# A change to a kernel

A Trainium2 kernel in raw Bass. Each change is traced through the code before it is run; then its result is given, and at the end why.

## The inputs

From the reference program:

~~~python
kernel_name = 'mk_gnn_ffn_d4_gnn_r32_202eb6'
~~~

The reference program's inputs, by name, type and shape:

~~~text
x: float32 [3125, 256]
src: int32 [50000]
dst: int32 [50000]
L0_gnn_W: float32 [256, 256]
L0_gnn_att_src: float32 [4, 64]
L0_gnn_att_dst: float32 [4, 64]
L0_gnn_bias: float32 [256]
L0_ffn_router_w: float32 [8, 256]
L0_ffn_w1: float32 [8, 256, 256]
L0_ffn_b1: float32 [8, 256]
L0_ffn_w2: float32 [8, 256, 256]
L0_ffn_b2: float32 [8, 256]
L1_gnn_W1: float32 [256, 256]
L1_gnn_a1_src: float32 [4, 64]
L1_gnn_a1_dst: float32 [4, 64]
L1_gnn_W2: float32 [256, 256]
L1_gnn_a2_src: float32 [1, 256]
L1_gnn_a2_dst: float32 [1, 256]
L1_ffn_U_i: float32 [256, 256]
L1_ffn_V_i: float32 [256, 256]
L1_ffn_b_i: float32 [256]
L1_ffn_U_f: float32 [256, 256]
L1_ffn_V_f: float32 [256, 256]
L1_ffn_b_f: float32 [256]
L1_ffn_U_c: float32 [256, 256]
L1_ffn_V_c: float32 [256, 256]
L1_ffn_b_c: float32 [256]
L1_ffn_U_o: float32 [256, 256]
L1_ffn_V_o: float32 [256, 256]
L1_ffn_b_o: float32 [256]
L2_gnn_W1: float32 [256, 256]
L2_gnn_b1: float32 [256]
L2_gnn_W2: float32 [256, 256]
L2_gnn_b2: float32 [256]
L2_gnn_W3: float32 [256, 256]
L2_gnn_b3: float32 [256]
L2_ffn_Wr: float32 [256, 8]
L2_ffn_br: float32 [8]
L2_ffn_ln_g: float32 [8, 256]
L2_ffn_ln_b: float32 [8, 256]
L2_ffn_W1: float32 [8, 256, 1024]
L2_ffn_b1: float32 [8, 1024]
L2_ffn_W2: float32 [8, 1024, 256]
L2_ffn_b2: float32 [8, 256]
L3_gnn_W: float32 [256, 256]
L3_ffn_Wg: float32 [256, 8]
L3_ffn_bg: float32 [8]
L3_ffn_W1: float32 [8, 256, 512]
L3_ffn_b1: float32 [8, 512]
L3_ffn_W2: float32 [8, 512, 256]
L3_ffn_b2: float32 [8, 256]
~~~

## The kernel

This version passes the check below. Parts that the changes do not touch are left out, as marked.

~~~python
import concourse.bass as bass
from concourse import mybir
from contextlib import ExitStack, contextmanager
N, E, D = 3125, 50000, 256
P, T = 125, 25
NN = N * N
HUGE = 1.0e30
CAP = 3.0e38
TOL = 2.0 ** -18
EPS = 1e-5
class Unit:
    def __init__(self, sem):
        self.sem, self.count, self.queue = sem, 0, []
class Program:
    NAMES = ("tensor", "vector", "scalar", "gpsimd", "sync")
    def __init__(self, nc, tag, lanes):
        self.nc = nc
        self.units = {n: Unit(nc.alloc_semaphore(f"{tag}_{n}")) for n in self.NAMES}
        self.lanes = [[nc.alloc_semaphore(f"{tag}_dma{i}"), 0] for i in range(lanes)]
    def add(self, name, fn, waits):
        u = self.units[name]
        u.count += 1
        u.queue.append((fn, [w for w in waits if w is not None], u.sem, 1))
        return (u.sem, u.count)
    def pe(self, fn, *waits):
        return self.add("tensor", fn, waits)
    def ve(self, fn, *waits):
        return self.add("vector", fn, waits)
    def se(self, fn, *waits):
        return self.add("scalar", fn, waits)
    def ge(self, fn, *waits):
        return self.add("gpsimd", fn, waits)
    def dma(self, lane, fn, *waits, by="sync"):
        at = self.lanes[lane]
        at[1] += 16
        self.units[by].queue.append((fn, [w for w in waits if w is not None], at[0], 16))
        return (at[0], at[1])
    def hold(self, name, *waits):
        self.units[name].queue.append((None, [w for w in waits if w is not None], None, 0))
    def flush(self):
        nc = self.nc
        with nc.Block() as block:
            for name in self.NAMES:
                queue, self.units[name].queue = self.units[name].queue, []
                def body(e, queue=queue):
                    passed = {}
                    if not queue:
                        e.nop()
                    for fn, waits, sem, by in queue:
                        for s, v in waits:
                            if passed.get(s.num, 0) < v:
                                e.wait_ge(s, v)
                                passed[s.num] = v
                        if fn is not None:
                            fn(e).then_inc(sem, by)
                block_of(block, name)(body)
    def numbers(self):
        nums = [u.sem.num for u in self.units.values()] + [s.num for s, _ in self.lanes]
        assert max(nums) - min(nums) + 1 == len(nums)
        return range(min(nums), max(nums) + 1)
    def rewind(self):
        for u in self.units.values():
            u.count = 0
        for lane in self.lanes:
            lane[1] = 0
def block_of(block, name):
    return {"tensor": block.tensor, "vector": block.vector, "scalar": block.scalar,
            "gpsimd": block.gpsimd, "sync": block.sync}[name]
class Ring:
    def __init__(self, items):
        self.items, self.free, self.at = list(items), [None] * len(items), -1
    def take(self):
        self.at = (self.at + 1) % len(self.items)
        return self.items[self.at], self.free[self.at], self.at
    def give(self, i, mark):
        self.free[i] = mark
def program(nc, a, upto=99, start=0):
    f32, bf16, i32 = mybir.dt.float32, mybir.dt.bfloat16, mybir.dt.int32
    ALU = mybir.AluOpType
    ACT = mybir.ActivationFunctionType
    AX = mybir.AxisListType
    p = Program(nc, "m", 24)
    q = Program(nc, "r", 1)
    top = ExitStack()
    names = [0]
    def sb(ctx, shape, dt=f32):
        names[0] += 1
        return ctx.enter_context(nc.sbuf_tensor(f"sb{names[0]}", shape, dt))
    @contextmanager
    def phase():
        with ExitStack() as ctx:
            yield ctx
            p.flush()
    A1 = nc.dram_tensor("adj", (NN + 128, 1), f32).ap()
    NEG = nc.dram_tensor("neg", (T, P, N), bf16).ap()
    ROWS = [nc.dram_tensor(f"rows{i}", (T * 4, P), f32).ap() for i in range(3)]
    KD = nc.dram_tensor("keys", (P, 400), f32).ap()
    adj = A1[0:NN, :].rearrange("(t p i) o -> t p (i o)", p=P, i=N)
    with top:
        PS = top.enter_context(nc.psum_tensor("ps", [128, 8, 512], f32))
        X = sb(top, [P, T, D])
        ident = sb(top, [128, 128])
        ones = sb(top, [128, 128])
        epsc = sb(top, [128, 1])
        deg = sb(top, [P, T])
        dis0 = sb(top, [P, T])
        dis1 = sb(top, [P, T])
        def bank(i, n=512, rows=128):
            return PS[0:rows, i, 0:n]
        def layernorm(ctx, src, dst, *waits):
            st = sb(ctx, [P, T, 6])
            mv = sb(ctx, [P, T, 2])
            rs = sb(ctx, [P, T, 2])
            for t in range(T):
                m = p.ve(lambda e, t=t: e.bn_stats(st[:, t, :], src[:, t, :]), *waits)
            for t in range(T):
                m = p.ve(lambda e, t=t: e.bn_aggr(mv[:, t, :], st[:, t, :]), m)
            m = p.se(lambda e: e.activation(rs[:, :, 0], mv[:, :, 1], ACT.Sqrt, bias=epsc[0:P, :]), m)
            m = p.ve(lambda e: e.reciprocal(rs[:, :, 1], rs[:, :, 0]), m)
            marks = []
            for t in range(T):
                marks.append(p.ve(lambda e, t=t: e.tensor_scalar(
                    dst[:, t, :], src[:, t, :], mv[:, t, 0:1], rs[:, t, 1:2], ALU.subtract, ALU.mult), m))
            return marks
        turn = [0]
        def evacuate(out, src, *marks):
            turn[0] += 1
            if turn[0] % 2:
                return p.se(lambda e: e.activation(out, src, ACT.Copy), *marks)
            return p.ve(lambda e: e.tensor_copy(out, src), *marks)
        def transposed(src, dst, marks, banks):
            out = []
            for g in range(7):
                ts = range(4 * g, min(4 * g + 4, T))
                both = []
                for h in range(2):
                    b, free, i = banks.take()
                    def go(e, ts=ts, h=h, b=b):
                        for n, t in enumerate(ts):
                            r = e.transpose(PS[:, b, n * P:n * P + P],
                                            src[:, t, h * 128:h * 128 + 128], ident[0:P, 0:P])
                        return r
                    m = p.pe(go, free, marks[ts[-1]])
                    n = len(ts) * P
                    m = evacuate(dst[:, h, 500 * g:500 * g + n], bank(b, n), m)
                    banks.give(i, m)
                    both.append(m)
                out.append(both)
            return out
        def rows_gemm(XT, W, marks, banks, sink, *waits):
            for t0 in range(0, T, 2):
                ts = range(t0, min(t0 + 2, T))
                b, free, i = banks.take()
                def go(e, ts=ts, b=b):
                    for n, t in enumerate(ts):
                        for k in range(2):
                            r = e.matmul(PS[0:P, b, n * D:n * D + D], XT[:, k, t * P:t * P + P],
                                         W[:, k, :], start=k == 0, stop=k == 1)
                    return r
                m = p.pe(go, free, *marks[ts[-1] // 4], *marks[ts[0] // 4], *waits)
                banks.give(i, sink(b, ts, m))
        def small_gemm(XT, W, n, marks, b, free, *waits):
            def go(e):
                for t in range(T):
                    for k in range(2):
                        r = e.matmul(PS[0:P, b, t * n:t * n + n], XT[:, k, t * P:t * P + P],
                                     W[:, k, :], start=k == 0, stop=k == 1)
                return r
            return p.pe(go, free, *[m for ms in marks for m in ms], *waits)
        def broadcast_row(ap, parts):
            return ap.unsqueeze(0).broadcast_to([parts, ap.shape[0]])
        with phase() as ctx:
            z = p.ge(lambda e: e.memset(ident[:, :], 0.0))
            p.ge(lambda e: e.affine_select(out=ident[:, :], in_=ident[:, :], compare_op=ALU.not_equal,
                                           fill=1.0, base=0, pattern=[[-1, 128]], channel_multiplier=1), z)
            p.ge(lambda e: e.memset(ones[:, :], 1.0))
            p.ge(lambda e: e.memset(epsc[:, :], EPS))
            p.hold("sync", p.dma(0, lambda e: e.dma_start(X[:, :, :], a["x"].rearrange("(t p) d -> p t d", p=P))))
        def edges(ctx):
            C, G = 400, 40
            se_, de = sb(ctx, [P, C], i32), sb(ctx, [P, C], i32)
            key = sb(ctx, [P, C])
            R = sb(ctx, [P, P, G])
            Q = sb(ctx, [P, G, P])
            low = sb(ctx, [P, P])
            cnt = sb(ctx, [P, C])
            dup = sb(ctx, [P, C])
            spare = sb(ctx, [P, 1])
            idx = sb(ctx, [P, C], i32)
            zero = sb(ctx, [P, N])
            z = p.ve(lambda e: e.memset(zero[:, :], 0.0))
            for t in range(T):
                zd = p.dma(3, lambda e, t=t: e.dma_start(adj[t], zero[:, :]), z)
            zd = p.dma(3, lambda e: e.dma_start(A1[NN:NN + 125, :], zero[:, 0:1]), z)
            l1 = p.dma(1, lambda e: e.dma_start(se_[:, :], a["src"].rearrange("(p c) -> p c", p=P)))
            l2 = p.dma(2, lambda e: e.dma_start(de[:, :], a["dst"].rearrange("(p c) -> p c", p=P)))
            m1 = p.ge(lambda e: e.memset(low[:, :], 1.0))
            m1 = p.ge(lambda e: e.affine_select(out=low[:, :], in_=low[:, :], compare_op=ALU.is_gt, fill=0.0,
                                                base=0, pattern=[[-1, P]], channel_multiplier=1), m1)
            m2 = p.ge(lambda e: e.iota(spare[:, :], [[0, 1]], base=NN, channel_multiplier=1,
                                       allow_small_or_imprecise_dtypes=True))
            k0 = p.ve(lambda e: e.scalar_tensor_tensor(key[:, :], se_[:, :], float(N), de[:, :],
                                                       ALU.mult, ALU.add), l1, l2)
            kd = p.dma(4, lambda e: e.dma_start(KD, key[:, :]), k0)
            flat = KD.rearrange("p c -> (p c)").unsqueeze(0).broadcast_to([P, P * C])\
                .rearrange("q (f c) -> q f c", c=C)
            read, done = None, None
            for g in range(C // G):
                s = slice(g * G, g * G + G)
                ld = p.dma(5, lambda e, s=s: e.dma_start(R[:, :, :], flat[:, :, s]), kd, read)
                m = p.ve(lambda e, s=s: e.tensor_tensor(
                    Q[:, :, :], R[:, :, :].rearrange("p f c -> p c f"),
                    key[:, s].unsqueeze(2).broadcast_to([P, G, P]), ALU.is_equal), ld, done)
                read = m
                m = p.ve(lambda e, s=s: e.tensor_reduce(cnt[:, s], Q[:, :, :], AX.X, ALU.add), m)
                m = p.ve(lambda e, s=s: e.tensor_tensor(
                    Q[:, :, :], Q[:, :, :], low[:, :].unsqueeze(1).broadcast_to([P, G, P]), ALU.mult), m, m1)
                m = p.ve(lambda e, s=s: e.tensor_reduce(dup[:, s], Q[:, :, :], AX.X, ALU.max), m)
                done = m
            m = p.ve(lambda e: e.tensor_scalar(zero[:, 0:C], key[:, :], spare[:, 0:1], None, ALU.subtract),
                     m, m2, zd)
            m = p.ve(lambda e: e.tensor_scalar(dup[:, :], dup[:, :], -1.0, 1.0, ALU.mult, ALU.add), m)
            m = p.ve(lambda e: e.tensor_tensor(zero[:, 0:C], zero[:, 0:C], dup[:, :], ALU.mult), m)
            m = p.ve(lambda e: e.tensor_scalar(idx[:, :], zero[:, 0:C], spare[:, 0:1], None, ALU.add), m)
            last = zd
            for c in range(C):
                last = p.dma(23, lambda e, c=c: e.indirect_dma_start(
                    A1, bass.IndirectOffsetOnAxis(idx[:, c:c + 1], 0), cnt[:, c:c + 1], None,
                    compute_op=ALU.add), m, last, by="gpsimd")
            p.hold("gpsimd", last)
        with phase() as ctx:
            edges(ctx)
        with phase() as ctx:
            tiles = Ring([sb(ctx, [P, T, P]) for _ in range(2)])
            outs = Ring([sb(ctx, [P, N], bf16) for _ in range(2)])
            banks = Ring(range(8))
            cols = A1[0:NN, :].rearrange("(t p i) o -> p t (i o)", p=P, i=N)
            dp = sb(ctx, [P, T, 7])
            z = p.ve(lambda e: e.memset(dp[:, :, :], 0.0))
            for bk in range(T):
                tile, free, i = tiles.take()
                ld = p.dma(1 + i, lambda e, tile=tile, bk=bk: e.dma_start(
                    tile[:, :, :], cols[:, :, bk * P:bk * P + P]), free)
                o, ofree, oi = outs.take()
                for g in range(7):
                    js = range(4 * g, min(4 * g + 4, T))
                    b, bfree, bi = banks.take()
                    def go(e, js=js, b=b, tile=tile):
                        for n, j in enumerate(js):
                            r = e.transpose(PS[0:P, b, n * P:n * P + P], tile[:, j, :], ident[0:P, 0:P])
                        return r
                    n = len(js) * P
                    last = p.pe(go, ld, bfree)
                    m = p.ve(lambda e, b=b, n=n, g=g, bk=bk: e.tensor_reduce(
                        dp[:, bk, g:g + 1], bank(b, n, P), AX.X, ALU.add), last, z)
                    m = p.ve(lambda e, b=b, n=n, g=g, o=o: e.tensor_scalar(
                        o[:, 500 * g:500 * g + n], bank(b, n, P), 0.0, -HUGE, ALU.is_equal, ALU.mult),
                        ofree)
                    banks.give(bi, m)
                tiles.give(i, last)
                outs.give(oi, p.dma(3 + oi, lambda e, o=o, bk=bk: e.dma_start(NEG[bk], o[:, :]), m, by="scalar"))
            p.hold("scalar", *outs.free)
            m = p.ve(lambda e: e.tensor_reduce(deg[:, :], dp[:, :, :], AX.X, ALU.add), m)
            tmp = sb(ctx, [P, T, 3])
            m1 = p.ve(lambda e: e.tensor_scalar(tmp[:, :, 0], deg[:, :], 1.0, None, ALU.add), m)
            m1 = p.se(lambda e: e.activation(tmp[:, :, 0], tmp[:, :, 0], ACT.Sqrt), m1)
            m1 = p.ve(lambda e: e.reciprocal(dis0[:, :], tmp[:, :, 0]), m1)
            m1 = p.ve(lambda e: e.tensor_scalar(tmp[:, :, 1], deg[:, :], 1.0, None, ALU.max), m1)
            m1 = p.se(lambda e: e.activation(tmp[:, :, 1], tmp[:, :, 1], ACT.Sqrt), m1)
            m1 = p.ve(lambda e: e.reciprocal(tmp[:, :, 1], tmp[:, :, 1]), m1)
            m1 = p.ve(lambda e: e.tensor_scalar(tmp[:, :, 2], deg[:, :], 0.0, None, ALU.is_gt), m1)
            p.ve(lambda e: e.tensor_tensor(dis1[:, :], tmp[:, :, 1], tmp[:, :, 2], ALU.mult), m1)
        def to_rows(ctx, cols, n, ROW, bank_i, lane, *waits):
            k = T * n
            tmp = sb(ctx, [k, P])
            flat = cols.rearrange("p t n -> p (t n)")
            m = p.pe(lambda e: e.transpose(PS[0:k, bank_i, 0:P], flat, ident[0:P, 0:P]), *waits)
            m = p.se(lambda e: e.activation(tmp[:, :], PS[0:k, bank_i, 0:P], ACT.Copy), m)
            return p.dma(lane, lambda e: e.dma_start(ROW[0:k, :], tmp[:, :]), m)
        def from_row(row, ROW, n, h, lane, *waits):
            src = ROW[0:T * n, :].rearrange("(t n) i -> n t i", n=n)[h]
            return p.dma(lane, lambda e: e.dma_start(
                row[:, :].rearrange("p (t i) -> p t i", i=P),
                src.unsqueeze(0).broadcast_to([P, T, P])), *waits)
        def attention(ctx, H, C, HA, SD, loops, finish):
            M = sb(ctx, [P, T, H])
            c1 = sb(ctx, [P, T, H])
            c2 = sb(ctx, [P, T, H])
            s2 = sb(ctx, [P, T, H])
            s8 = sb(ctx, [P, T, H])
            sc = sb(ctx, [P, T, H])
            with ExitStack() as c:
                SR = [sb(c, [P, N]) for _ in range(H)]
                negs = Ring([sb(c, [P, N], bf16) for _ in range(3)])
                junk = Ring([sb(c, [P, N], bf16) for _ in range(2)])
                notI = sb(c, [P, P])
                ni = p.ve(lambda e: e.tensor_scalar(notI[:, :], ident[0:P, 0:P], -1.0, 1.0, ALU.mult, ALU.add))
                m = p.ve(lambda e: e.tensor_copy(sc[:, :, :], SD[:, :, 0:H]))
                m = to_rows(c, sc[:, :, :], H, ROWS[0], 0, 11, m)
                marks = [from_row(SR[h], ROWS[0], H, h, 12 + h, m) for h in range(H)]
                for b in range(T):
                    neg, free, i = negs.take()
                    ld = p.dma(1 + i, lambda e, neg=neg, b=b: e.dma_start(neg[:, :], NEG[b]), free)
                    if loops:
                        ld = p.ve(lambda e, neg=neg, b=b: e.tensor_tensor(
                            neg[:, b * P:b * P + P], neg[:, b * P:b * P + P], notI[:, :], ALU.mult), ld, ni)
                    for h in range(H):
                        j, jfree, ji = junk.take()
                        m = p.ve(lambda e, j=j, neg=neg, h=h, b=b: e.tensor_tensor_reduce(
                            out=j[:, :], in0=neg[:, :], in1=SR[h][:, :], scale=1.0, scalar=-HUGE,
                            op0=ALU.add, op1=ALU.max, accum_out=M[:, b, h:h + 1]), ld, marks[h], jfree)
                        junk.give(ji, m)
                    negs.give(i, m)
                d = SD[:, :, H:2 * H]
                m = p.ve(lambda e: e.tensor_tensor(c1[:, :, :], M[:, :, :], d, ALU.add), m)
                m = p.ve(lambda e: e.scalar_tensor_tensor(M[:, :, :], c1[:, :, :], 0.2, c1[:, :, :],
                                                          ALU.mult, ALU.max), m)
                m = p.ve(lambda e: e.tensor_scalar(c1[:, :, :], d, 0.8, None, ALU.mult), m)
                m = p.ve(lambda e: e.tensor_scalar(s8[:, :, :], SD[:, :, 0:H], 0.8, None, ALU.mult), m)
# ... lines 320 to 323 left out
                r2 = to_rows(c, c2[:, :, :], H, ROWS[2], 2, 17, m)
                p.hold("sync", r1, r2)
                p.flush()
            wide = C > 128
            G = min(H, 2)
            R = [[sb(ctx, [P, N]) for _ in range(2)] for _ in range(G)]
            sets = ([range(0, 7), range(7, 13), range(13, 19), range(19, 25)] if wide else
                    [range(0, 9), range(9, 17), range(17, 25)])
            most = len(sets[0])
            work = Ring([sb(ctx, [P, most * P]) for _ in range(9)])
            ads = Ring([sb(ctx, [P, most * P]) for _ in range(5 if wide else 4)])
            turned = Ring([sb(ctx, [C + 1, most * P]) for _ in range(G)]) if not wide else None
            spare = Ring((6, 7))
            whole = {}
            last = [[None, None] for _ in range(G)]
            added = [[None, None] for _ in range(G)]
            ended = [None] * G
            pending, later = [], []
            count = [0]
            def closing(g, h, tiles, mark):
                if wide:
                    for n, t in enumerate(tiles):
                        s = PS[0:P, n, 0:C + 1].unsqueeze(1)
                        ends = yield from finish(h, t, 1, s, mark)
                        ended[g] = ends
                    return
                OT, free, oi = turned.take()
                marks = []
                for b, (lo, n) in enumerate(pieces(tiles)):
                    marks.append(evacuate(OT[:, lo:lo + n], PS[0:C + 1, 3 * g + b, 0:n], mark, free))
                ended[g] = marks
                yield
                for t0 in range(0, len(tiles), 5):
                    ts = tiles[t0:t0 + 5]
                    b, bfree, bi = spare.take()
                    def go(e, b=b, t0=t0, k=len(ts)):
                        for n in range(k):
                            r = e.transpose(PS[0:P, b, n * (C + 1):(n + 1) * (C + 1)],
                                            OT[:, (t0 + n) * P:(t0 + n + 1) * P], ident[0:C + 1, 0:C + 1])
                        return r
                    m = p.pe(go, bfree, *marks)
                    turned.give(oi, m)
                    yield
                    s = PS[0:P, b, 0:len(ts) * (C + 1)].rearrange("p (t c) -> p t c", c=C + 1)
                    end = yield from finish(h, ts[0], len(ts), s, m)
                    spare.give(bi, end)
                    yield
            def pieces(tiles):
                k = 3 if len(tiles) == 9 else 4
                return [(t * P, k * P) for t in range(0, len(tiles), k)]
            def advance():
                if later and next(later[0], "end") == "end":
                    later.pop(0)
            def second(u):
                h, g, j, tiles, w, wi, ad, ai, ld, first_mark = u
                n = len(tiles) * P
                if loops and j in tiles and ld not in whole:
                    whole[ld] = p.ve(lambda e, at=(j - tiles[0]) * P: e.tensor_tensor(
                        ad[:, at:at + P], ad[:, at:at + P], ident[0:P, 0:P], ALU.add), ld)
                ld = whole.get(ld, ld)
                mk = p.se(lambda e: e.activation(w[:, 0:n], w[:, 0:n], ACT.Exp, bias=s2[:, j, h:h + 1]),
                          first_mark)
                mk = p.ve(lambda e: e.scalar_tensor_tensor(
                    w[:, 0:n], w[:, 0:n], CAP, ad[:, 0:n], ALU.min, ALU.mult), mk, ld)
                masked.setdefault(ai, []).append(mk)
                if g == G - 1:
                    ads.give(ai, masked.pop(ai))
                def go(e):
                    if wide:
                        for n in range(len(tiles)):
                            r = e.matmul(PS[0:P, n, 0:C + 1], w[:, n * P:n * P + P], HA[:, j, h, :],
                                         start=j == 0, stop=j == T - 1)
                    else:
                        for b, (lo, k) in enumerate(pieces(tiles)):
                            r = e.matmul(PS[0:C + 1, 3 * g + b, 0:k], HA[:, j, h, :], w[:, lo:lo + k],
                                         start=j == 0, stop=j == T - 1)
                    return r
# ... lines 401 to 442 left out
        def gat(XTm, banks, ctx, XT, W, WN, AB, H, C, HA, SD):
# ... lines 444 to 450 left out
            b, free, i = banks.take()
            def go(e):
                for k in range(2):
                    for c in range(2):
                        r = e.matmul(PS[:, b, 64 * k:64 * k + 2 * H], wn[:, c, k * 128:k * 128 + 128],
                                     ab[:, c, :], start=c == 0, stop=c == 1)
                return r
# ... lines 458 to 467 left out
            def sink(b, ts, m):
                return evacuate(HA[:, ts[0]:ts[-1] + 1, :, 0:C],
                                bank(b, len(ts) * D, P).rearrange("p (t h c) -> p t h c", h=H, c=C), m)
            rows_gemm(XT, w, XTm, banks, sink, l1)
        def reciprocals(rec, k, s, C, mark):
            m = p.ve(lambda e: e.tensor_scalar(rec[:, 0:k, :], s[:, :, C:C + 1], 1e-16, None, ALU.add), mark)
            m = p.ve(lambda e: e.reciprocal(rec[:, 0:k, :], rec[:, 0:k, :]), m)
            return rec[:, 0:k, :].broadcast_to([P, k, C]), m
        if start < 1 <= upto:
            with phase() as ctx:
                HA = sb(ctx, [P, T, 4, 65])
                SD = sb(ctx, [P, T, 8])
                with ExitStack() as c:
                    XN = sb(c, [P, T, D])
                    XT = sb(c, [128, 2, N])
# ... lines 483 to 492 left out
                bl = p.dma(10, lambda e: e.dma_start(bias[:, :], broadcast_row(a["L0_gnn_bias"], P)))
                def finish(h, t0, k, s, mark):
                    r, m = reciprocals(rec, k, s, 64, mark)
                    end = m = p.ve(lambda e: e.tensor_tensor(o[:, 0:k, :], s[:, :, 0:64], r, ALU.mult), m)
# ... lines 497 to 509 left out
        def routing(ctx, XT, xm, Wr, bias, norm, banks):
            wr = sb(ctx, [128, 2, 8])
            L = sb(ctx, [P, T, 8])
            R = sb(ctx, [P, T, 8])
# ... lines 514 to 531 left out
            iob = io[:, :].unsqueeze(1).broadcast_to([P, T, 8])
            def red(src, op, m):
                return p.ve(lambda e: e.tensor_reduce(s1[:, :, 0], src[:, :, :], AX.X, op), m)
            def tt(out, x, y, op, m, *w):
                return p.ve(lambda e: e.tensor_tensor(out[:, :, :], x[:, :, :] if x is not None else None, y, op),
                            m, *w)
            if norm is not None:
# ... lines 539 to 543 left out
                m = tt(L, L, sx, ALU.mult, m)
            def first(src, out, m):
                m = red(src, ALU.max, m)
                m = tt(K, src, sx, ALU.is_equal, m)
                m = p.ve(lambda e: e.scalar_tensor_tensor(K[:, :, :], K[:, :, :], -8.0, iob, ALU.mult, ALU.add),
                         m, i0)
                m = red(K, ALU.min, m)
                return tt(out, K, sx, ALU.is_equal, m)
# ... lines 552 to 564 left out
        def experts(ctx, XT, xm, Cw, cm, W1, b1, W2, b2, hid, scale, banks1, banks2, xready):
# ... lines 566 to 576 left out
            CT = sb(ctx, [8, N])
            b2s = sb(ctx, [8, D])
            l2 = p.dma(11, lambda e: e.dma_start(b2s[:, :], b2))
            for g in range(7):
                ts = range(4 * g, min(4 * g + 4, T))
                b, free, i = banks1.take()
                def go(e, ts=ts, b=b):
                    for n, t in enumerate(ts):
                        r = e.transpose(PS[0:8, b, n * P:n * P + P], Cw[:, t, :], ident[0:P, 0:P])
                    return r
# ... lines 587 to 591 left out
            for t0 in range(0, T, 2):
                ts = range(t0, min(t0 + 2, T))
                b, free, i = banks2.take()
                def go(e, ts=ts, b=b):
                    for n, t in enumerate(ts):
                        r = e.matmul(PS[0:P, b, n * D:n * D + D], CT[:, t * P:t * P + P], b2s[:, :],
                                     start=True, stop=True)
                    return r
# ... lines 600 to 606 left out
            def load(ex):
                i = ex % 2
                w = used[i]
                loads[ex] = [
                    p.dma(1 + 3 * i, lambda e, i=i, ex=ex: e.dma_start(
                        w1s[i][:, :, :], W1[ex].rearrange("(k p) n -> p k n", p=128)), w),
                    p.dma(2 + 3 * i, lambda e, i=i, ex=ex: e.dma_start(
                        w2s[i][:, :, :], W2[ex].rearrange("(k p) n -> p k n", p=128)), w),
                    p.dma(3 + 3 * i, lambda e, i=i, ex=ex: e.dma_start(b1s[i][:, :], b1[ex]), w)]
            def up(ex, g):
# ... lines 617 to 629 left out
                for c in range(nh):
                    b, free, bi = banks1.take()
                    def go(e, b=b, c=c):
                        for k in range(2):
                            r = e.matmul(bank(b, n), w1s[i][:, k, 128 * c:128 * c + 128], src(k),
                                         start=k == 0, stop=k == 1)
                        return r
# ... lines 637 to 642 left out
                return ht, hi, last
            def down(ex, g, ht, hi, ready):
                nonlocal xlast
                i = ex % 2
                ts = range(4 * g, min(4 * g + 4, T))
                for t0 in range(0, len(ts), 2):
                    pair = ts[t0:t0 + 2]
                    b, free, bi = banks2.take()
                    def go(e, b=b, pair=pair, t0=t0):
                        for n in range(len(pair)):
                            for c in range(nh):
                                r = e.matmul(PS[0:P, b, n * D:n * D + D],
                                             ht[:, c, (t0 + n) * P:(t0 + n) * P + P],
                                             w2s[i][:, c, :], start=c == 0, stop=c == nh - 1)
                        return r
# ... lines 658 to 681 left out
        if start < 2 <= upto:
            with phase() as ctx:
                XT = sb(ctx, [128, 2, N])
                banks = Ring(range(4))
                with ExitStack() as c:
                    XN = sb(c, [P, T, D])
# ... lines 688 to 695 left out
        if start < 3 <= upto:
            with phase() as ctx:
                H1 = sb(ctx, [P, T, D])
                with ExitStack() as c0:
                    HA = sb(c0, [P, T, 4, 65])
                    SD = sb(c0, [P, T, 8])
                    with ExitStack() as c:
                        XN = sb(c, [P, T, D])
                        XT = sb(c, [128, 2, N])
# ... lines 705 to 709 left out
                    rec = sb(c0, [P, 7, 1])
                    def finish(h, t0, k, s, mark):
                        x = H1[:, t0:t0 + k, 64 * h:64 * h + 64]
                        r, m = reciprocals(rec, k, s, 64, mark)
                        end = m = p.ve(lambda e: e.tensor_tensor(x, s[:, :, 0:64], r, ALU.mult), m)
                        yield
                        p.ve(lambda e: e.tensor_scalar(x, x, 0.0, None, ALU.max), m)
                        return end
                    attention(c0, 4, 64, HA, SD, False, finish)
                    p.flush()
                with ExitStack() as c0:
                    HB = sb(c0, [P, T, 1, 257])
                    SD = sb(c0, [P, T, 2])
                    with ExitStack() as c:
                        XT = sb(c, [128, 2, N])
# ... lines 725 to 729 left out
                    o = sb(c0, [P, 1, 256])
                    def finish2(h, t0, k, s, mark):
                        r, m = reciprocals(rec, 1, s, 256, mark)
                        end = m = p.ve(lambda e: e.tensor_tensor(o[:, :, :], s[:, :, 0:256], r, ALU.mult), m)
                        x = X[:, t0:t0 + 1, :]
                        p.ve(lambda e: e.tensor_tensor(x, x, o[:, :, :], ALU.add), m)
                        return [end]
                        yield
                    attention(c0, 1, 256, HB, SD, False, finish2)
                    p.flush()
        if start < 4 <= upto:
            L, NC = 25, 125
            with ExitStack() as ctx:
                XG = sb(ctx, [128, 6, N])
                HS = sb(ctx, [128, 2, N])
                V = sb(ctx, [128, 2, 6, 128])
                with ExitStack() as c:
                    XT = sb(c, [128, 2, N])
                    U = sb(c, [128, 2, 6, 128])
                    bg = sb(c, [128, 6])
                    XN = sb(c, [P, T, D])
# ... lines 751 to 764 left out
                    for g in range(7):
                        n = min(500, N - 500 * g)
                        for m6 in range(6):
                            b, free, i = banks.take()
                            def go(e, b=b, m6=m6, g=g, n=n):
                                for k in range(2):
                                    r = e.matmul(bank(b, n), U[:, k, m6, :], XT[:, k, 500 * g:500 * g + n],
                                                 start=k == 0, stop=k == 1)
                                return r
# ... lines 774 to 793 left out
                with nc.Fori(0, NC):
                    flag = nc.values_load(go_on[0:1, 0:1], min_val=0, max_val=1)
                    nc.all_engine_barrier(sem_only=True)
                    with nc.If(flag == 1):
# ... lines 798 to 800 left out
                        for s in range(L):
# ... lines 802 to 804 left out
                            for b, gates in ((2 * (s % 2), (4, 5)), (2 * (s % 2) + 1, (0, 1, 2, 3))):
                                def go(e, b=b, gates=gates, hprev=hprev):
                                    for n, g6 in enumerate(gates):
                                        for k in range(2):
                                            r = e.matmul(PS[:, b, n * 128:n * 128 + NC], V[:, k, g6, :],
                                                         hprev(k), start=k == 0, stop=k == 1)
                                    return r
# ... lines 812 to 849 left out
                for t0 in range(0, T, 2):
                    ts = range(t0, min(t0 + 2, T))
                    b, free, i = banks.take()
                    def go(e, ts=ts, b=b):
                        for n, t in enumerate(ts):
                            for k in range(2):
                                r = e.transpose(PS[0:P, b, n * D + 128 * k:n * D + 128 * k + 128],
                                                HS[:, k, t * P:t * P + P], ident[:, :])
                        return r
# ... lines 859 to 863 left out
        def convolution(ctx, banks, XT, xm, W, dis, HS, finish):
            w = sb(ctx, [128, 2, D])
            l1 = p.dma(1, lambda e: e.dma_start(w[:, :, :], W.rearrange("(k p) n -> p k n", p=128)))
            def sink(b, ts, m):
                k = len(ts)
                return p.ve(lambda e: e.tensor_tensor(
                    HS[:, ts[0]:ts[0] + k, :], bank(b, k * D, P).rearrange("p (t d) -> p t d", d=D),
                    dis[:, ts[0]:ts[0] + k].unsqueeze(2).broadcast_to([P, k, D]), ALU.mult), m)
# ... lines 872 to 876 left out
            for tiles in (range(0, half), range(half, T)):
                lo, n = tiles[0] * P, len(tiles) * P
                for j in range(T):
                    ad, free, i = ads.take()
                    ld = p.dma(2 + i, lambda e, ad=ad, j=j, lo=lo, n=n: e.dma_start(
                        ad[:, 0:n], adj[j][:, lo:lo + n]), free)
                    def go(e, ad=ad, j=j, tiles=tiles):
                        for n, t in enumerate(tiles):
                            r = e.matmul(PS[0:P, n // 2, (n % 2) * D:(n % 2) * D + D],
                                         ad[:, n * P:n * P + P], HS[:, j, :],
                                         start=(j == 0 and n % 2 == 0), stop=j == T - 1,
                                         skip_group_check=True)
                        return r
# ... lines 890 to 894 left out
        if start < 5 <= upto:
            with phase() as ctx:
                Y = sb(ctx, [P, T, D])
                XT = sb(ctx, [128, 2, N])
                HS = sb(ctx, [P, T, D])
# ... lines 900 to 925 left out
        if start < 6 <= upto:
            with phase() as ctx:
                banks = Ring(range(4))
                XT = sb(ctx, [128, 2, N])
                Cw = sb(ctx, [P, T, 8])
                none = [()] * 7
                with ExitStack() as c0:
                    XN = sb(c0, [P, T, D])
# ... lines 934 to 946 left out
        if start < 7 <= upto:
            with phase() as ctx:
                Y = sb(ctx, [P, T, D])
                XT = sb(ctx, [128, 2, N])
                HS = sb(ctx, [P, T, D])
# ... lines 952 to 955 left out
                def finish3(ts, s, m):
                    k = len(ts)
                    dd = dis1[:, ts[0]:ts[0] + k].unsqueeze(2).broadcast_to([P, k, D])
                    x = X[:, ts[0]:ts[0] + k, :]
                    o, free, i = outs.take()
                    m = end = p.ve(lambda e: e.tensor_tensor(o[:, 0:k, :], s, dd, ALU.mult), m, free)
                    outs.give(i, p.ve(lambda e: e.tensor_tensor(x, x, o[:, 0:k, :], ALU.add), m))
                    return end
                convolution(ctx, banks, XT, xm, a["L3_gnn_W"], dis1, HS, finish3)
        if start < 8 <= upto:
            with phase() as ctx:
                XT = sb(ctx, [128, 2, N])
                banks = Ring(range(4))
                with ExitStack() as c:
                    XN = sb(c, [P, T, D])
# ... lines 971 to 1009 left out
def kernel(**inputs):
# ... lines 1011 to 1015 left out
    for name, v in laid_out(inputs).items():
        arrays[f"in_{name}"] = v
        args[name] = nc.dram_tensor(f"in_{name}", v.shape, _mybir.dt.from_np(v.dtype), kind="ExternalInput").ap()
    args["out"] = nc.dram_tensor("out_0", (3125, 256), _mybir.dt.float32, kind="ExternalOutput").ap()
# ... lines 1020 to 1023 left out
~~~

## The check

Each version is built for the chip and then run in the instruction-level simulator with its race detector on. The run must end, and the outputs must be finite and agree with the reference within bounds. A version can fail by a data race, a semaphore race, a deadlock, NaN or inf, wrong values, a read of memory that it has not written, or a refusal by the build. The simulator fills memory that was never written with NaN and refuses most reads of bytes that still belong to an earlier tile.

## Change 1, to the kernel above

~~~diff
--- before.py
+++ after.py
@@ -8,6 +8,7 @@
 CAP = 3.0e38
 TOL = 2.0 ** -18
 EPS = 1e-5
+W, FOLD, ROWE = 18, 782, 2906
 class Unit:
     def __init__(self, sem):
         self.sem, self.count, self.queue = sem, 0, []
@@ -75,12 +76,13 @@
     def give(self, i, mark):
         self.free[i] = mark
 def program(nc, a, upto=99, start=0):
-    f32, bf16, i32 = mybir.dt.float32, mybir.dt.bfloat16, mybir.dt.int32
+    f32, bf16, i32, f16 = mybir.dt.float32, mybir.dt.bfloat16, mybir.dt.int32, mybir.dt.float16
     ALU = mybir.AluOpType
     ACT = mybir.ActivationFunctionType
     AX = mybir.AxisListType
     p = Program(nc, "m", 24)
     q = Program(nc, "r", 1)
+    fb = Program(nc, "f", 7)
     top = ExitStack()
     names = [0]
     def sb(ctx, shape, dt=f32):
@@ -94,6 +96,7 @@
     A1 = nc.dram_tensor("adj", (NN + 128, 1), f32).ap()
     NEG = nc.dram_tensor("neg", (T, P, N), bf16).ap()
     ROWS = [nc.dram_tensor(f"rows{i}", (T * 4, P), f32).ap() for i in range(3)]
+    EP = nc.dram_tensor("table", (ROWE, W * 4), f32).ap()
     KD = nc.dram_tensor("keys", (P, 400), f32).ap()
     adj = A1[0:NN, :].rearrange("(t p i) o -> t p (i o)", p=P, i=N)
     with top:
@@ -224,13 +227,11 @@
             m = p.ve(lambda e: e.tensor_scalar(idx[:, :], zero[:, 0:C], spare[:, 0:1], None, ALU.add), m)
             last = zd
             for c in range(C):
-                last = p.dma(23, lambda e, c=c: e.indirect_dma_start(
+                last = p.dma(-1, lambda e, c=c: e.indirect_dma_start(
                     A1, bass.IndirectOffsetOnAxis(idx[:, c:c + 1], 0), cnt[:, c:c + 1], None,
                     compute_op=ALU.add), m, last, by="gpsimd")
             p.hold("gpsimd", last)
-        with phase() as ctx:
-            edges(ctx)
-        with phase() as ctx:
+        def masks(ctx):
             tiles = Ring([sb(ctx, [P, T, P]) for _ in range(2)])
             outs = Ring([sb(ctx, [P, N], bf16) for _ in range(2)])
             banks = Ring(range(8))
@@ -260,7 +261,178 @@
                 tiles.give(i, last)
                 outs.give(oi, p.dma(3 + oi, lambda e, o=o, bk=bk: e.dma_start(NEG[bk], o[:, :]), m, by="scalar"))
             p.hold("scalar", *outs.free)
-            m = p.ve(lambda e: e.tensor_reduce(deg[:, :], dp[:, :, :], AX.X, ALU.add), m)
+            p.ve(lambda e: e.tensor_reduce(deg[:, :], dp[:, :, :], AX.X, ALU.add), m)
+        redo = sb(top, [1, 1], i32)
+        flat = EP.rearrange("r c -> (r c)")
+        cols = A1[0:NN, :].rearrange("(t p i) o -> p t (i o)", p=P, i=N)
+        with ExitStack() as ctx:
+            ioN = sb(ctx, [128, N])
+            ioF = sb(ctx, [128, FOLD], f16)
+            at = sb(ctx, [128, T], i32)
+            S = [sb(ctx, [128, FOLD + 2], bf16) for _ in range(8)]
+            with ExitStack() as c:
+                se_, de = sb(c, [P, 400], i32), sb(c, [P, 400], i32)
+                rec = sb(c, [P, 400, 4])
+                sf, df_ = sb(c, [P, 400]), sb(c, [P, 400])
+                ge_ = [sb(c, [P, 400]) for _ in range(3)]
+                below = sb(c, [P, T, 400])
+                cnt = sb(c, [P, T])
+                af = sb(c, [128, T])
+                part = sb(c, [128, 1])
+                pad = sb(c, [16, 577])
+                l1 = p.dma(1, lambda e: e.dma_start(se_[:, :], a["src"].rearrange("(p c) -> p c", p=P)))
+                l2 = p.dma(2, lambda e: e.dma_start(de[:, :], a["dst"].rearrange("(p c) -> p c", p=P)))
+                g0 = p.ge(lambda e: e.iota(ioN[:, :], [[1, N]], base=0, channel_multiplier=0,
+                                           allow_small_or_imprecise_dtypes=True))
+                g1 = p.ge(lambda e: e.iota(part[:, :], [[0, 1]], base=0, channel_multiplier=1,
+                                           allow_small_or_imprecise_dtypes=True))
+                m = p.ve(lambda e: e.memset(pad[:, :], -1.0))
+                zd = p.dma(3, lambda e: e.dma_start(
+                    flat[4 * E:ROWE * W * 4].rearrange("(p c) -> p c", p=16), pad[:, :]), m)
+                for t in S:
+                    m = p.ve(lambda e, t=t: e.memset(t[:, FOLD:FOLD + 1], 1.0))
+                    m = p.ve(lambda e, t=t: e.memset(t[:, FOLD + 1:FOLD + 2], 0.0))
+                m0 = p.ve(lambda e: e.memset(rec[:, :, 3], 0.0))
+                ms = p.ve(lambda e: e.tensor_copy(sf[:, :], se_[:, :]), l1)
+                md = p.ve(lambda e: e.tensor_copy(df_[:, :], de[:, :]), l2)
+                mg = [p.ve(lambda e, k=k: e.tensor_scalar(ge_[k][:, :], sf[:, :], float(FOLD * (k + 1)), None,
+                                                          ALU.is_ge), ms) for k in range(3)]
+                m = ms
+                for k in range(3):
+                    m = p.ve(lambda e, k=k: e.scalar_tensor_tensor(
+                        sf[:, :], ge_[k][:, :], -float(FOLD), sf[:, :], ALU.mult, ALU.add), m, mg[2])
+                w1 = p.ve(lambda e: e.tensor_copy(rec[:, :, 1], sf[:, :]), m)
+                m = p.ve(lambda e: e.tensor_scalar(sf[:, :], ge_[0][:, :], 63.0, 1.0, ALU.mult, ALU.add), w1)
+                m = p.ve(lambda e: e.scalar_tensor_tensor(sf[:, :], ge_[1][:, :], 4032.0, sf[:, :],
+                                                          ALU.mult, ALU.add), m)
+                w2 = p.ve(lambda e: e.scalar_tensor_tensor(rec[:, :, 2], ge_[2][:, :], 258048.0, sf[:, :],
+                                                           ALU.mult, ALU.add), m)
+                w0 = p.ve(lambda e: e.tensor_copy(rec[:, :, 0], df_[:, :]), md)
+                wd = p.dma(4, lambda e: e.dma_start(
+                    flat[0:4 * E].rearrange("(p c) -> p c", p=P),
+                    rec[:, :, :].rearrange("p c k -> p (c k)")), m0, w0, w1, w2)
+                m = p.ve(lambda e: e.tensor_tensor(
+                    below[:, :, :], df_[:, :].unsqueeze(1).broadcast_to([P, T, 400]),
+                    ioN[0:P, 0:T * P].rearrange("p (t i) -> p t i", i=P)[:, :, 0:1].broadcast_to([P, T, 400]),
+                    ALU.is_lt), md, g0)
+                m = p.ve(lambda e: e.tensor_reduce(cnt[:, :], below[:, :, :], AX.X, ALU.add), m)
+                m = p.pe(lambda e: e.matmul(PS[:, 0, 0:T], ones[0:P, :], cnt[:, :], start=True, stop=True), m)
+                m = p.ve(lambda e: e.tensor_scalar(af[:, :], PS[:, 0, 0:T], 1.0 / W, -0.55, ALU.mult, ALU.add), m)
+                m = p.ve(lambda e: e.tensor_scalar(af[:, :], af[:, :], 0.0, None, ALU.max), m)
+                m = p.ve(lambda e: e.tensor_copy(at[:, :], af[:, :]), m)
+                m = p.ve(lambda e: e.tensor_copy(af[:, :], at[:, :]), m)
+                m = p.ve(lambda e: e.tensor_scalar(af[:, :], af[:, :], part[:, 0:1], None, ALU.add), m, g1)
+                p.ve(lambda e: e.tensor_copy(at[:, :], af[:, :]), m)
+                p.ve(lambda e: e.tensor_copy(ioF[:, :], ioN[:, 0:FOLD]), g0)
+                p.hold("sync", zd, wd)
+                p.flush()
+            egs = Ring([sb(ctx, [128, W, 4]) for _ in range(3)])
+            dts = Ring([sb(ctx, [128, W, P], bf16) for _ in range(2)])
+            hots = Ring(S)
+            sums = Ring((0, 2))
+            vis = Ring([sb(ctx, [P, 2, 392], i32) for _ in range(2)])
+            qis = Ring([sb(ctx, [P, FOLD], i32) for _ in range(3)])
+            ats = Ring([sb(ctx, [P, 4 * FOLD]) for _ in range(2)])
+            outs = Ring([sb(ctx, [P, N], bf16) for _ in range(2)])
+            oas = Ring([sb(ctx, [P, T, P]) for _ in range(2)])
+            banks = Ring(range(4, 8))
+            def front(b):
+                eg, free, ei = egs.take()
+                ld = p.dma(-1, lambda e: e.indirect_dma_start(
+                    eg[:, :, :].rearrange("p w k -> p (w k)"), None, EP,
+                    bass.IndirectOffsetOnAxis(at[:, b:b + 1], 0)), *(free or []), by="gpsimd")
+                dt, free, di = dts.take()
+                for w in range(W):
+                    md = p.ge(lambda e, w=w: e.tensor_scalar(
+                        dt[:, w, :], ioN[:, b * P:b * P + P], eg[:, w, 0:1], None, ALU.is_equal), ld, free)
+                bank2, bfree, bi = sums.take()
+                for w in range(W):
+                    hot, hfree, hi = hots.take()
+                    ms = p.ve(lambda e, w=w, hot=hot: e.tensor_scalar(
+                        hot[:, 0:FOLD], ioF[:, :], eg[:, w, 1:2], eg[:, w, 2:3], ALU.is_equal, ALU.mult),
+                        ld, hfree)
+                    def go(e, w=w, hot=hot):
+                        for k in range(2):
+                            r = e.matmul(PS[0:P, bank2 + k, 0:392], dt[:, w, :], hot[:, 392 * k:392 * k + 392],
+                                         start=w == 0, stop=w == W - 1)
+                        return r
+                    m = p.pe(go, ms, md, *((bfree or []) if w == 0 else []))
+                    hots.give(hi, m)
+                egs.give(ei, [ms, md])
+                dts.give(di, m)
+                return b, bank2, bi, m
+            def back(b, bank2, bi, mark):
+                vi, free, vv = vis.take()
+                m1 = p.se(lambda e: e.activation(vi[:, :, :], PS[0:P, bank2:bank2 + 2, 0:392], ACT.Copy),
+                          mark, free)
+                m2 = p.ve(lambda e: e.tensor_copy(deg[:, b:b + 1],
+                                                  PS[0:P, bank2 + 1, FOLD - 392:FOLD - 391]), mark)
+                sums.give(bi, [m1, m2])
+                A, afree, ai = ats.take()
+                flat_v = vi[:, :, :].rearrange("p a c -> p (a c)")
+                for k in range(4):
+                    qi, free, qq = qis.take()
+                    m = p.ve(lambda e, k=k, qi=qi: e.tensor_scalar(
+                        qi[:, :], flat_v[:, 0:FOLD], 6 * k, 63, ALU.logical_shift_right, ALU.bitwise_and),
+                        m1, free)
+                    mc = p.se(lambda e, k=k, qi=qi: e.activation(
+                        A[:, FOLD * k:FOLD * k + FOLD], qi[:, :], ACT.Copy), m, *(afree or []))
+                    qis.give(qq, mc)
+                vis.give(vv, m)
+                o, free, oi = outs.take()
+                mn = p.ve(lambda e: e.tensor_scalar(o[:, :], A[:, 0:N], 0.0, -HUGE, ALU.is_equal, ALU.mult),
+                          mc, free)
+                outs.give(oi, p.dma(1 + oi, lambda e: e.dma_start(NEG[b], o[:, :]), mn, by="sync"))
+                oa, ofree, ii = oas.take()
+                for g in range(7):
+                    js = range(4 * g, min(4 * g + 4, T))
+                    bk, bfree, bki = banks.take()
+                    def go(e, js=js, bk=bk):
+                        for n, j in enumerate(js):
+                            r = e.transpose(PS[0:P, bk, n * P:n * P + P], A[:, j * P:j * P + P],
+                                            ident[0:P, 0:P])
+                        return r
+                    mt = p.pe(go, mc, bfree)
+                    m = p.se(lambda e, js=js, bk=bk: e.activation(
+                        oa[:, js[0]:js[-1] + 1, :].rearrange("p t i -> p (t i)"),
+                        bank(bk, len(js) * P, P), ACT.Copy), mt, ofree)
+                    banks.give(bki, m)
+                ats.give(ai, [mn, mt])
+                oas.give(ii, p.dma(3 + ii, lambda e: e.dma_start(cols[:, :, b * P:b * P + P], oa[:, :, :]), m,
+                                   by="sync"))
+            before = None
+            for b in range(T):
+                now = front(b)
+                if before:
+                    back(*before)
+                before = now
+            back(*before)
+            p.hold("sync", *outs.free, *oas.free)
+            p.flush()
+            rd = sb(ctx, [P, 2])
+            rr = sb(ctx, [1, 4])
+            m = p.ve(lambda e: e.tensor_reduce(rd[:, 0:1], deg[:, :], AX.X, ALU.add))
+            m = p.ve(lambda e: e.tensor_reduce(rd[:, 1:2], deg[:, :], AX.X, ALU.max), m)
+            def go(e):
+                e.matmul(PS[0:1, 0, 0:2], ones[0:P, 0:1], rd[:, :], start=True, stop=True)
+                return e.transpose(PS[0:1, 1, 0:P], rd[:, 1:2], ident[0:P, 0:P])
+            m = p.pe(go, m)
+            m1 = p.ve(lambda e: e.tensor_scalar(rr[:, 0:1], PS[0:1, 0, 0:1], float(E), None, ALU.not_equal), m)
+            m2 = p.ve(lambda e: e.tensor_reduce(rr[:, 1:2], PS[0:1, 1, 0:P], AX.X, ALU.max), m)
+            m2 = p.ve(lambda e: e.tensor_scalar(rr[:, 2:3], rr[:, 1:2], 63.0, None, ALU.is_gt), m2)
+            p.ve(lambda e: e.tensor_tensor(redo[:, :], rr[:, 0:1], rr[:, 2:3], ALU.max), m1, m2)
+            p.flush()
+        flag = nc.values_load(redo[0:1, 0:1], min_val=0, max_val=1)
+        nc.all_engine_barrier(sem_only=True)
+        with nc.If(flag == 1):
+            main, p = p, fb
+            with phase() as ctx:
+                edges(ctx)
+            with phase() as ctx:
+                masks(ctx)
+            p = main
+        with phase() as ctx:
+            m = None
             tmp = sb(ctx, [P, T, 3])
             m1 = p.ve(lambda e: e.tensor_scalar(tmp[:, :, 0], deg[:, :], 1.0, None, ALU.add), m)
             m1 = p.se(lambda e: e.activation(tmp[:, :, 0], tmp[:, :, 0], ACT.Sqrt), m1)
~~~

### Trace

**Step 1, the diff in order.**
- Constants `W, FOLD, ROWE = 18, 782, 2906`; dtype `f16`.
- `fb = Program(nc, "f", 7)`: 12 new semaphores.
- `EP`, DRAM table (2906, 72).
- `edges`: the accumulate lane changes from 23 to -1. The former second phase becomes `masks(ctx)`.
- New block 1: edge records to `EP`, window starts to `at`, PSUM bank 0.
- New block 2: `front`/`back`; banks 0 to 3 for sums, 4 to 7 for transposes; lanes -1 and 1 to 4; writes `NEG`, `A1`, `deg`.
- New block 3: `redo` from banks 0 and 1.
- `values_load`, `nc.If`, with `p` rebound to `fb` around `edges` and `masks`. The `dis0`/`dis1` phase starts with `m = None`.

**Step 2, names and lanes.** Could a lambda see the wrong `p`, `b` or `eg`? `front` and `back` bind `eg`, `dt`, `bank2`, `A`, `o`, `oa` once per call, and loop variables travel as defaults. `phase` and `edges` read `p` from the enclosing cell, so they see `fb`. `edges` uses lanes 1 to 5 and -1 (index 6 of 7), `masks` uses 1 to 4; all exist. `add` drops `None`, so `m = None` is legal; `deg` was written before an earlier block ended.

**Step 3, table.** Is all of `EP` written? Records fill 4·50000 = 200000 floats. The tail is 2906·72 − 200000 = 9232 = 16·577, exactly `pad`. `p.hold("sync", zd, wd)` orders both before block 2. `sf` is read by three `is_ge` ops, and its first overwrite waits `mg[2]`; `w1` reads it before the next overwrite, which waits `w1`. Weights are 1, 1+63=64, 64+4032=4096 and 4096+258048=262144, all powers of two and exact in bf16.

**Step 4, windows.** With r edges below t·125, start is the int of r/18 − 0.55. For r/18 = q+f, f ≤ 17/18, the result is q−1 or q under rounding or truncation, so the first edge is covered. The highest index is about 2777+127 = 2904 < 2906. A window holds 2304 edges, while a block of 125 nodes averages 2000. Does this need sorted `dst`? Yes, and `laid_out` is left out. A missed edge makes the sum of `deg` differ from E, and `redo` becomes 1. No edge is counted twice, because `dt` matches only the block's own destinations. Unsorted input takes the former path through `fb`, which zeroes `adj` and rewrites `NEG` and `deg`.

**Step 5, gather semaphore.** Can two gathers share lane 23 in flight? The GpSimd queue holds gather 0, then 18 `tensor_scalar` ops that wait `ld` = 16, then gather 1. So gather b+1 issues only after gather b reached its full count. The skill's DMA page warns about shared in-flight counts; this wait keeps one in flight. Gather 3 reuses slot 0 and waits `[ms, md]` of trip 0, the last readers on both engines.

**Step 6, products.** Trip 0: banks 0,1; hots slots 0..7, then w=8 waits the PE mark of w=0. Each `go` waits `ms` and `md`, and `md` is the last of 18, so `dt` is complete. Matmuls write 392 columns into each of two banks, `start` at w=0 in each: separate zero regions. Columns 782 and 783 of each S are set in block 1, so all 784 are written. Column 782 is 1, landing at index 390 of the second bank, which `FOLD - 392:FOLD - 391` reads. Trip 2 reuses banks 0,1 after `[m1, m2]` of `back(0)`; trip 24 waits `back(22)`. Each is queued before it is needed.

**Step 7, bank sharing.** `m1` (ScalarE) reads banks bank2 and bank2+1; `m2` (VectorE) reads bank2+1, and both wait `mark`, neither the other. Is this a conflict? Nothing orders the two. The skill's PSUM page says that ScalarE and VectorE reads of one bank and quadrant at the same time collide. For a middle trip, VectorE has 18 hot ops of `front(b+1)` before `m2`, while ScalarE takes `m1` once `mark` and its earlier copies are done; a real overlap is improbable. At the end, ScalarE has seven copies of `back(23)` before `m1` while VectorE has only `mn`, then a one-column `m2`, so it probably finishes first. Neither writes the bank, so no bytes conflict. It remains an open hazard that a strict bank checker could report.

**Step 8, unpacking.** Counts stay below 64 per digit when degree ≤ 63, and the sum is at most 2^24−1, exact in fp32 and int32. Shift and mask work on int32 in and out, which raw-bit mode keeps exact. `vis` is given back with the last shift; `qis` with its copy; `A` with `[mn, mt]`, the last readers on VectorE and PE. Columns reach 4·782 = 3128 ≥ 3125. Degree above 63 sets `redo`.

**Step 9, layout.** The product has destination on partitions and source on columns, the same as former `NEG[bk]`. The transpose gives source on partitions, and `cols[:, :, b*P:b*P+P]` stores it as adj[src, dst]. All 25 trips cover NN. Transposes go through banks 4 to 7, read by ScalarE only. NEG uses lanes 1,2 and A1 lanes 3,4; slot reuse waits that lane's previous DMA, and the `hold` drains both rings. Writes through the A1 view contain each address once.

**Step 10, deadlock.** PE order is front(b), transposes(b−1), front(b+1). The transposes need ScalarE copies, which need VectorE shifts of `back(b-1)`, queued ahead of hots of front(b+1). Hots of front(b) need only the gather's `ld` and PE work already queued, which itself needs GpSimd's `dt`. No cycle appears.

**Step 11, operands and space.** GpSimd touches only SBUF. `ioF` values to 781 are exact in fp16, and both pointer scalars are fp32. PSUM is written by PE only. Block 2 holds about 27 KB of top tensors, 27 KB of `ioN`/`ioF`/`at`/`S` and 88 KB of rings, far below the usable size. `redo` adds a few bytes to later phases.

**Step 12, the test.** Both bank reads follow the PE mark of the final transpose, and PE finishes in order. `redo` is 0 or 1. The barrier after `values_load` precedes the branch, and `fb` has its own semaphores, so skipping it leaves the counts of `p` intact.

**Step 13, weighing.** No certain fault was found. The riskiest new access is the pair `m1`/`m2` on bank2+1: reads only, separated by queued work but by no semaphore, so timing rather than a wait keeps them apart. The riskiest new data path, the `eg` gather, is closed by the `ld` waits on GpSimd. The forecast is a pass, with a bank conflict as the main alternative.

Verdict before the run: it passes the check (chance of passing: 75 in 100).

### Result

The version failed with a data race.

~~~text
PsumBankConflict: PSUM bank conflict (core 0): DVE READ(ps) and the earlier Activation READ(ps) both use PSUM bank 1, partitions 0-31, and nothing orders them: the earlier instruction is Activation instruction #1 and engine DVE is only synchronized with Activation instructions through #0.
Prior Instruction I-3462 : ACT Activation wait:S[m_tensor]>=19 out=[dt.int32@sb38_set:[[784, 125], [1, 784]]] in=[dt.float32@ps_set:[[4096, 125], [512, 2], [1, 392]], 0, 1, 0] func=ActivationFunctionType.Copy  update:S[m_scalar]++1
Current Instruction I-2359 : DVE TensorCopy out=[dt.float32@sb5_set:[[25, 125], [1, 1]]] in=[dt.float32@ps_set+902:[[4096, 125], [1, 1]]]  update:S[m_vector]++1
~~~

## Trying a fix

Step 7 found this: `m1` (Activation #1, two banks of 392) and `m2` (TensorCopy into `deg`, sb5) both read bank 1. It is trip 0: m_tensor 19 = 1+18 marks, and offset 902 = 512+390. A repair must order the pair; `m2` should wait `m1`.

~~~diff
--- before.py
+++ after.py
@@ -367,5 +367,5 @@
                           mark, free)
                 m2 = p.ve(lambda e: e.tensor_copy(deg[:, b:b + 1],
-                                                  PS[0:P, bank2 + 1, FOLD - 392:FOLD - 391]), mark)
+                                                  PS[0:P, bank2 + 1, FOLD - 392:FOLD - 391]), mark, m1)
                 sums.give(bi, [m1, m2])
                 A, afree, ai = ats.take()
~~~

VectorE now reads bank `bank2 + 1` only after ScalarE has finished with it, in all 25 trips, and PE reuse still waits for both. No deadlock follows: the next shift already waits for `m1`, and `m1` needs only PE marks and a shift queued earlier. Counts and space stay the same. Banks 4 to 7 have one reader, and the test block reads on VectorE alone. The remaining risk is a fault in code that had not yet run, such as the conditional path. Chance of passing: 86 in 100.

The patched version passed the check.

The pass confirms that a wait on `m1` orders the two reads of bank `bank2 + 1`; the patched version was not run on a chip. It cures the fault and gives up only the chance for `m2` to overlap `m1`, since the next shift already waits for `m1`. "A repair must order the pair" is too strong: taking one of the two reads off the bank would also do. The printed lines of the change show no other bank that two engines access without an order.

## Why change 1 failed

The rule comes from the Trainium skill's PSUM page and from the message: two engines on one bank and quadrant must be ordered, reads against reads included. A common wait on `mark` orders each reader after PE, not the readers among themselves. Before the change there were no product banks; in the mask phase both reads of each transpose bank, a `tensor_reduce` and a `tensor_scalar`, stood in VectorE's queue, so no second engine read it.

On a chip, overlapping reads raise `PSUM_COLLISION` and can return wrong data, which could spoil `deg` or the unpacked counts. The hazard is real there, though whether the two reads overlap in this schedule is not run.

The trace in hindsight. Step 7 found the exact pair, and even cited the rule that ScalarE and VectorE reads collide. It then let the pair go on an estimate: "a real overlap is improbable" and "Neither writes the bank, so no bytes conflict". The check asks for an order, not for a likely gap in time. Step 13 repeated the error by ranking an unordered bank access below a pass, calling it no certain fault although the missing order does not depend on the schedule.

The timing estimate itself is not shown wrong. On the first trip ScalarE has no earlier copies in this block, so `m1` starts as soon as `mark` arrives, while `m2` stands behind the 18 `hot` operations of `front(1)` in VectorE's queue. That makes an overlap unlikely there, but no wait on `m1` excludes it.

Step 4 says a block "averages 2000" edges, which is right (50000/25), and the patched version keeps the window code.

To carry over. When a change lets two engines access one PSUM bank and quadrant, whether they read or write and whether or not they touch the same bytes, look for an order between the two accesses, by a direct wait or a chain of waits. For two readers a common wait on the PE mark gives no such order, and neither does an estimate of their timing.
